# A change to a kernel

A Trainium2 kernel in raw Bass. Each change is traced through the code before it is run; then its result is given, and at the end why.

## The inputs

From the reference program:

~~~python
kernel_name = 'mk_macaron_d2_jaxref_r8_9ea11f'
~~~

The reference program's inputs, by name, type and shape:

~~~text
L0_attn_x: float32 [16, 512, 128]
L0_attn_W_qkv: float32 [384, 128]
L0_attn_W_o: float32 [128, 128]
L0_ffn_base_w: float32 [128, 128]
L0_ffn_base_b: float32 [128]
L0_ffn_gate_w: float32 [10, 128]
L0_ffn_lora_A: float32 [8, 16, 128]
L0_ffn_lora_B: float32 [8, 128, 16]
L1_attn_Wq: float32 [128, 128]
L1_attn_Wf: float32 [128, 128]
L1_attn_Wi: float32 [128, 128]
L1_attn_Wo: float32 [128, 128]
L1_ffn_g_shared: float32 [128]
L1_ffn_W1_s: float32 [2, 128, 512]
L1_ffn_b1_s: float32 [2, 512]
L1_ffn_W2_s: float32 [2, 512, 128]
L1_ffn_b2_s: float32 [2, 128]
L1_ffn_g_routed: float32 [128]
L1_ffn_W1_r: float32 [8, 128, 512]
L1_ffn_b1_r: float32 [8, 512]
L1_ffn_W2_r: float32 [8, 512, 128]
L1_ffn_b2_r: float32 [8, 128]
L1_ffn_centroids: float32 [128, 8]
~~~

## The kernel

This version passes the check below. Parts that the changes do not touch are left out, as marked.

~~~python
from contextlib import ExitStack
import numpy as np
import concourse.bass as bass
from concourse import mybir
ALU = mybir.AluOpType
ACT = mybir.ActivationFunctionType
AX = mybir.AxisListType
F32 = mybir.dt.float32
F32R = mybir.dt.float32r
BF16 = mybir.dt.bfloat16
U32 = mybir.dt.uint32
I32 = mybir.dt.int32
P = 128
NB, SEQ, D = 16, 512, 128
# ... lines 15 to 21 left out
def along(ap, axis, count):
    a = ap.unsqueeze(axis)
    shape = list(a.shape)
    shape[axis] = count
    return a.broadcast_to(shape)
# ... lines 27 to 32 left out
class Experts:
    E, E_S, E_R, HID = 10, 2, 8, 512
    JOBS = 2 * E
    RING = 5
    C = HID // P
    ROW = 4 * HID + 8
    BLOCK = 512
    TOKENS = NB * SEQ
    REGION = TOKENS + BLOCK
    BLOCKS = 2 * TOKENS // BLOCK + E_R - 1
    LINE = D + 4
    def __init__(self, nc, ctx, w):
# ... lines 45 to 47 left out
        self.packed = nc.dram_tensor("experts_packed", (self.E, P, self.ROW), F32R, kind="Internal").ap()
        self.slots = nc.dram_tensor("experts_slots", (self.E_R * self.REGION + self.BLOCK, self.LINE), F32,
                                    kind="Internal").ap()
        self.answers = nc.dram_tensor("experts_answers", (2 * self.TOKENS, D), F32, kind="Internal").ap()
        self.gk = sb("gk", [P, TILES, 2])
        self.cent = sb("cent", [P, self.E_R])
        self.before = sb("before", [P, P], BF16)
        self.ones = sb("ones", [P, P], BF16)
        self.table = sb("table", [P, w["route"].shape[1]])
        at = 0
        def part(width):
            nonlocal at
            at += width
            return self.table[:, at - width:at]
# ... lines 62 to 67 left out
        self.block = part(self.BLOCKS)
# ... lines 69 to 77 left out
        def sem(n):
            self.sems.append(own.enter_context(nc.semaphore(f"experts_{n}")))
            return self.sems[-1]
# ... lines 81 to 87 left out
    def load(self, sp):
# ... lines 89 to 95 left out
        for job in range(self.JOBS):
            r, e, at = job % R, job % self.E, 2 * H * (job // self.E)
            sp.wait_ge(self.low_ready, job + 1)
            sp.dma_start(self.packed[e, :, at:at + H].bitcast(F32),
                         self.high[:, r, :].bitcast(F32)).then_inc(self.stored[r], 16)
            sp.dma_start(self.packed[e, :, at + H:at + 2 * H].bitcast(F32),
# ... lines 102 to 108 left out
    def split_high(self, act, r, i):
        job = i * self.RING + r
        act.wait_ge(self.raw_in[r], i * 16 + 16)
        if not isinstance(i, int) or i > 0:
# ... lines 113 to 123 left out
def lora_moe_stage(nc, m, name, w, x_dram=None, experts=None):
# ... lines 125 to 128 left out
    with ExitStack() as ctx:
# ... lines 130 to 132 left out
        def sem(n):
            sems.append(ctx.enter_context(nc.semaphore(f"{name}_{n}")))
            return sems[-1]
# ... lines 136 to 181 left out
        jobs_of = lambda k: ((0, 1, 2), (3, 4))[k] if experts is not None else ()
        if experts is not None:
# ... lines 184 to 187 left out
        def _(sp):
            if x_dram is not None:
# ... lines 190 to 196 left out
            if x_dram is not None:
# ... lines 198 to 202 left out
            if experts is not None:
                experts.load(sp)
        n_weights = 16 * (7 if x_dram is not None else 5)
# ... lines 206 to 213 left out
        is_first = lambda n: isinstance(n, int) and n == 0
        is_last = lambda n: isinstance(n, int) and n == PASSES - 1
        @block.gpsimd
        def _(pool):
# ... lines 218 to 224 left out
            def body(k, i):
# ... lines 226 to 230 left out
                pool.tensor_tensor(x, x, along(bias[:, :], 1, G), ALU.add).then_inc(biased, 1)
# ... lines 232 to 236 left out
        def _(act):
# ... lines 238 to 244 left out
            def copy(to, psum, ready, n):
                for f, half in enumerate(HALVES):
                    act.wait_ge(psum, n * 2 + (f + 1))
                    act.activation(to[:, half.start:half.stop, :], ps_T[:, half.start:half.stop, :],
# ... lines 249 to 267 left out
            if experts is not None:
# ... lines 269 to 272 left out
        def _(pe):
            def turn(n):
                for f, half in enumerate(HALVES):
# ... lines 276 to 279 left out
            def first_products(k, n):
                for f, half in enumerate(HALVES):
# ... lines 282 to 291 left out
            def outputs(k, n):
                if not is_first(n):
                    pe.wait_ge(x_done, n)
                for f, half in enumerate(HALVES):
# ... lines 296 to 316 left out
        def _(dve):
            def moments(n):
                if x_dram is not None:
                    dve.wait_ge(x_in, n * 16 + 16)
                if not is_first(n):
                    dve.wait_ge(rstd_ready, n)
                for t in range(G):
                    dve.bn_stats(stats[:, t, :], x_of[:, n * G + (t + m.first), :])
                dve.drain()
                for t in range(G):
                    dve.bn_aggr(mv[:, t, :], stats[:, t, :])
                dve.drain()
                dve.tensor_scalar(minus_mean[:, :], mv[:, :, 0], -1.0, None, ALU.mult)
                dve.tensor_scalar(var_eps[:, :], mv[:, :, 1], LN_EPS, None, ALU.add).then_inc(var_ready, 1)
            def shift_gates(n):
                dve.wait_ge(zg_ready, n + 1)
                dve.tensor_reduce(gmax[:, :], ps_zg[:, :, P:P + E_ALL], AX.X, ALU.max)
                dve.drain()
                dve.tensor_tensor(gexp[:, :, :], ps_zg[:, :, P:P + E_ALL], along(gmax[:, :], 2, E_ALL),
                                  ALU.subtract).then_inc(gates_shifted, 1)
            def weigh(n):
                dve.wait_ge(gates_exp, n + 1)
                dve.memset(den[:, :], 0.0)
                for t in range(G):
                    dve.max(top[:, t, :], gexp[:, t, :])
                dve.drain()
                for t in range(G):
                    dve.max_index(idx[:, t, :], top[:, t, :], gexp[:, t, :])
                dve.drain()
                dve.tensor_copy(idxf[:, :, :], idx[:, :, 0:2])
                dve.drain()
                dve.scalar_tensor_tensor(out=tw[:, :, :], in0=idxf[:, :, :], scalar=float(E_TRUE),
                                         in1=top[:, :, 0:2], op0=ALU.is_lt, op1=ALU.mult)
                iota = along(m.iota8[:, :], 1, G)
                for k, hot in enumerate((hot0, hot1)):
                    dve.tensor_tensor(hot[:, :, :], iota, along(idxf[:, :, k], 2, E_TRUE), ALU.is_equal)
                dve.drain()
                dve.tensor_tensor(den[:, :], tw[:, :, 0], tw[:, :, 1], ALU.add)
                dve.drain()
                dve.scalar_tensor_tensor(out=den[:, :], in0=den[:, :], scalar=0.0, in1=den[:, :],
                                         op0=ALU.is_le, op1=ALU.add)
                dve.drain()
                dve.reciprocal(rden[:, :], den[:, :])
                dve.drain()
                dve.scalar_tensor_tensor(out=tw[:, :, :], in0=tw[:, :, :], scalar=2.0,
                                         in1=along(rden[:, :], 2, 2), op0=ALU.mult, op1=ALU.mult)
                dve.drain()
                for k, hot in enumerate((hot0, hot1)):
                    dve.tensor_tensor(hot[:, :, :], hot[:, :, :], along(tw[:, :, k], 2, E_TRUE), ALU.mult)
                dve.drain()
                dve.tensor_tensor(ew[:, :, :], hot0[:, :, :], hot1[:, :, :], ALU.add)
                dve.drain()
                if not is_first(n):
                    dve.wait_ge(zwT_psum, n * 2)
                dve.tensor_tensor(zw[:, :, :].rearrange("p t (e r) -> p t e r", r=RANK),
                                  ps_zg[:, :, 0:P].rearrange("p t (e r) -> p t e r", r=RANK),
                                  along(ew[:, :, :], 3, RANK), ALU.mult).then_inc(zw_ready, 1)
            def residual(n):
                x = x_of[:, bass.ds(n * G + m.first, G), :]
                dve.wait_ge(biased, n + 1)
                dve.wait_ge(y_ready, n + 1)
                dve.scalar_tensor_tensor(out=x, in0=ps_y, scalar=0.5, in1=x, op0=ALU.mult,
                                         op1=ALU.add).then_inc(x_done, 1)
            def body(k, i):
                n = i * 2 + k
                if not is_last(n):
                    moments(n + 1)
                shift_gates(n)
                weigh(n)
                if not is_first(n):
                    residual(n - 1)
            if x_dram is not None:
                dve.memset(m.minus_half[:, :], -0.5)
                dve.memset(m.half[:, :], 0.5)
                dve.memset(x_of[:, 0:m.first, :], 0.0)
                dve.memset(x_of[:, m.first + TILES:m.first + TILES + 2 * NT, :], 0.0)
            moments(0)
            dve.wait_ge(weights_in, n_weights)
            dve.tensor_scalar(bias[:, :], bias[:, :], 0.5, None, ALU.mult)
            dve.drain()
            steps(dve, body)
            residual(PASSES - 1)
        running.close()
        retire(nc, sems + (experts.sems if experts is not None else []))
def attention_stage(nc, m, name, w):
# ... lines 402 to 409 stand in the diff
    HALF = H // 2
    side_of = lambda h: h % 2
    FILLS = ([(w, (h,)) for w in range(2) for h in range(4)] + [(2, (0, 2)), (2, (1, 3)), (3, (0, 2, 4, 6)), (3, (1, 3, 5, 7))]
             + [(w, (h,)) for w in range(2) for h in range(4, 8)] + [(2, (4, 6)), (2, (5, 7))])
    SCORES = [FILLS[l ^ 1] for l in range(len(FILLS))]
    RING = len(FILLS)
    UNITS = 2 * RING
    W_AT = ((6, 10, 13), (17, 21, 23))
    W_TILES = ((0,), (1,), (2, 3))
    W_FILLS = ((4, 8, 12), (16, 20, 22))
    WIDE = 10
    width_of = lambda w: (NT - w) * P
    E_MAXIMA, E_LAST_O, E_TOKENS, E_OUT, E_TURN, E_Q, E_K, E_V, E_HALF = 2, 4, 7, 9, 11, 13, 16, 20, 25
    A_TOKENS, A_TURN, A_V = 8, 12, 22
    V_MAXIMA, V_LAST_O, V_NORM, V_OUT, V_Q, V_K, V_HALF, V_HALF_READ = 3, 5, 6, 10, 14, 17, 22, 26
    E_O, A_O, V_O = (21, 30, 41), (15, 25, 37), (23, 32, 43)
    V_W = 32
    with ExitStack() as ctx:
        sems = []
        def sb(n, shape, dt=F32):
            return ctx.enter_context(nc.sbuf_tensor(f"{name}_{n}", shape, dt))
        def sem(n):
            sems.append(ctx.enter_context(nc.semaphore(f"{name}_{n}")))
            return sems[-1]
        w_proj = sb("w_proj", [P, 4, P])
        w_v = sb("w_v", [P, P])
        w_o = sb("w_o", [P, P])
        cos = sb("cos", [P, N])
        sin = sb("sin", [P, N])
        ident_b = sb("ident_b", [P, P], BF16)
        mask_qk = sb("mask_qk", [P, 2, P + ROWS], BF16)
        mask_kq = sb("mask_kq", [P, 2, P + ROWS], BF16)
        stats = sb("stats", [P, NT, 6])
        mv = sb("mv", [P, NT, 2])
        var_eps = sb("var_eps", [P, NT])
        rstd = sb("rstd", [P, NT])
        xn = sb("xn", [P, NT, P])
# ... lines 447 to 452 stand in the diff
        ks = [sb(f"ks{k}", [P, H // 2, N], BF16) for k in range(2)]
        v_aug = [sb(f"v_aug{k}", [P, NT, H, V_W]) for k in range(2)]
        rowmax = sb("rowmax", [P, NT, H])
        mparts = [sb(f"mparts{f}", [P, NT, P], BF16) for f in range(2)]
        mT = [sb(f"mT{f}", [3 * HALF, N], BF16) for f in range(2)]
        probs = sb("probs", [P, RING, N])
        oT = sb("oT", [P, N])
        inv = sb("inv", [P, NT, 4])
        o_tok = sb("o_tok", [P, NT, P])
        o_tokT = sb("o_tokT", [P, N])
        junk = sb("junk", [P, 4])
        weights_in = sem("weights_in")
        stacks_set = [sem(f"stacks_set{k}") for k in range(2)]
        var_ready = sem("var_ready")
        rstd_ready = sem("rstd_ready")
        xn_ready = sem("xn_ready")
        xT_psum = sem("xT_psum")
        xT_ready = sem("xT_ready")
# ... lines 471 to 477 stand in the diff
        stack_in = [sem(f"stack_in{f}") for f in range(2)]
        score_psum = sem("score_psum")
        max_read = sem("max_read")
        mparts_ready = sem("mparts_ready")
        mT_psum = sem("mT_psum")
        mT_ready = sem("mT_ready")
        m_in = [sem(f"m_in{f}") for f in range(2)]
        exp_psum = sem("exp_psum")
        exp_ready = sem("exp_ready")
        pv_done = sem("pv_done")
        o_read = sem("o_read")
        oT_psum = sem("oT_psum")
        o_norm = sem("o_norm")
        o_tokT_psum = sem("o_tokT_psum")
        o_tokT_ready = sem("o_tokT_ready")
        out_psum = sem("out_psum")
        x_done = sem("x_done")
        ps_exp = [m.psum[:, 0, :], m.psum[:, 1, :]]
        ps_score = [m.psum[:, 2, :], m.psum[:, 3, :]]
        ps_o = [m.psum[:, 4, :], m.psum[:, 5, :]]
        is_first = lambda n: isinstance(n, int) and n == 0
        score_bank = lambda n, j: (ps_score + ps_exp)[j % 4] if is_first(n) else ps_score[j % 2]
        ps_a, ps_b = m.psum[:, 6, :], m.psum[:, 7, :]
        tiles = lambda bank: bank.rearrange("p (t c) -> p t c", c=P)
# ... lines 502 to 508 stand in the diff
        @block.sync
        def _(sp):
# ... lines 511 to 544 stand in the diff
            sp.wait_ge(m_in[1], 32 * NB)
        def set_stacks(engine, k):
            for r in range(2):
                engine.memset(ks[k][r * ROWS + ROWS // 2:(r + 1) * ROWS, :, :], -1.0).then_inc(stacks_set[k], 1)
        def set_values(engine, k):
            engine.memset(v_aug[k][:, :, :, :], 0.0).then_inc(stacks_set[k], 1)
            engine.drain()
            engine.memset(v_aug[k][:, :, :, DH:DH + 1], 1.0).then_inc(stacks_set[k], 1)
        @block.gpsimd
        def _(pool):
            def inverse_std(count):
                pool.wait_ge(var_ready, count)
                pool.tensor_tensor(rstd[:, :], var_eps[:, :], m.minus_half[:, 0:NT], ALU.pow).then_inc(rstd_ready, 1)
            def split(count, copied, sides=(0, 1)):
# ... lines 559 to 567 stand in the diff
                    pool.tensor_tensor(part[:, 1, :], r[:, :], part[:, 0, :], ALU.subtract)
# ... lines 569 to 577 stand in the diff
            inverse_std(2)
            split(1, None, (1,))
            set_values(pool, 1)
            split(2, 1)
            with pool.Fori(0, BODIES) as i:
                for k in range(2):
                    inverse_std(i * 2 + (k + 3))
                    split(i * 2 + (k + 3), i * 2 + (k + 2))
        @block.scalar
        def _(act):
            def turn(count):
                act.wait_ge(xT_psum, count)
                act.activation(xT[:, :], ps_a, ACT.Copy).then_inc(xT_ready, 1)
            def read_v(count):
                act.wait_ge(v_psum, count)
                act.activation(v_new[:, :, :], tiles(ps_a), ACT.Copy).then_inc(v_read, 1)
            act.activation(junk[:, 2:3], m.half[:, 0:1], ACT.Exp).then_inc(exp_ready, 1)
            act.activation(junk[:, 3:4], m.half[:, 0:1], ACT.Exp).then_inc(exp_ready, 1)
            act.activation(junk[:, 1:2], m.half[:, 0:1], ACT.Exp).then_inc(o_read, 1)
            act.drain()
            def values(k):
                act.activation(v_aug[k][:, :, :, 0:DH], v_new[:, :, :].rearrange("p t (h d) -> p t h d", d=DH),
                               ACT.Copy).then_inc(v_ready, 1)
            for s in range(2):
                turn(s + 1)
                read_v(s + 1)
                act.drain()
                if s == 0:
                    act.wait_ge(stacks_set[0], 4)
                    values(0)
            act.wait_ge(stacks_set[1], 4)
            def end_of(s):
                act.wait_ge(pv_done, s * GROUPS + 2)
                act.wait_ge(oT_psum, s * 4 + 1)
                act.activation(oT[:, :], ps_o[1], ACT.Copy).then_inc(o_read, 1)
            def tokens_of(s):
                act.wait_ge(o_tokT_psum, s + 1)
                act.activation(o_tokT[:, :], ps_a, ACT.Copy).then_inc(o_tokT_ready, 1)
            with act.Fori(0, BODIES) as i:
                for k in range(2):
                    s = i * 2 + k
                    def read_o(g):
                        act.wait_ge(pv_done, s * GROUPS + (g + 3))
                        act.wait_ge(oT_psum, s * 4 + (g + 2))
                        act.activation(oT[:, :], ps_o[g % 2], ACT.Copy).then_inc(o_read, 1)
                    for j in range(UNITS):
                        f, (kt, heads) = j // RING, FILLS[j % RING]
                        n = len(heads) * width_of(kt)
                        act.wait_ge(exp_psum, s * UNITS + (j + 1))
                        if j % RING == 0:
                            act.wait_ge(pv_done, s * GROUPS + (2 * f + 1))
                        if j % RING == WIDE:
                            act.wait_ge(pv_done, s * GROUPS + (2 * f + 2))
                        act.activation(probs[:, j % RING, 0:n], ps_exp[j % 2][:, 0:n], ACT.Exp,
                                       scale=SCALE).then_inc(exp_ready, 1)
                        if j == 1:
                            end_of(s)
                        if j == 2:
                            values(1 - k)
                        if j == A_TOKENS:
                            tokens_of(s)
                        if j == A_TURN:
                            turn(s + 3)
                        if j == A_V:
                            read_v(s + 3)
                        if j in A_O:
                            read_o(A_O.index(j))
            end_of(NB)
            tokens_of(NB)
        @block.tensor
        def _(pe):
            def turn(count):
                pe.wait_ge(xn_ready, count)
                for t in range(NT):
                    last = pe.transpose(ps_a[:, t * P:(t + 1) * P], xn[:, t, :], m.ident[:, :])
                last.then_inc(xT_psum, 1)
            def project(side, count):
                if side == 0:
                    pe.wait_ge(xT_ready, count)
                    pe.wait_ge(x_done, count)
                else:
                    pe.wait_ge(rope_read, count * 4 - 2)
                pe.matmul(ps_a, w_proj[:, 2 * side, :], xT[:, :], start=True, stop=True)
                pe.matmul(ps_b, w_proj[:, 2 * side + 1, :], xT[:, :], start=True, stop=True).then_inc(proj_psum, 1)
# ... lines 662 to 667 left out
            def products(out, stationary, moving, k, rows, fill, base, tile_of, spread_of):
                w, heads = fill
                n, r = width_of(w), side_of(heads[0])
                for a, hh in enumerate(heads):
                    at = (base + hh) // 2
                    last = pe.matmul(out[:, a * n:(a + 1) * n], stationary[k][r * ROWS:r * ROWS + rows, at, tile_of(w)],
                                     moving[k][r * ROWS:r * ROWS + rows, at, spread_of(w)], start=(a == 0), stop=False)
            def mask(out, table, fill, part, at):
                w, heads = fill
                n, r = width_of(w), side_of(heads[0])
                tile = out[:, 0:len(heads) * n].rearrange("p (a c) -> p a c", c=n)[:, :, at:at + ROWS]
                rows = slice(r * ROWS, (r + 1) * ROWS)
                return pe.matmul(tile, table[rows, part, 0:P], along(table[rows, part, P:P + ROWS], 1, len(heads)),
# ... lines 681 to 684 left out
            later = lambda w: slice(w * P, N)
            def score_free(n, j):
                if not is_first(n):
                    pe.wait_ge(max_read, n * UNITS + (j + 1))
                elif j >= 4:
                    pe.wait_ge(max_read, j - 1)
                if j % RING == 0:
                    pe.wait_ge(stack_in[j // RING], n * (16 * BLOCKS) + 16 * BLOCKS)
            def score_products(k, n, j):
                products(score_bank(n, j), qs, ks, k, K_QK, SCORES[j % RING], HALF * (j // RING), last_tile, first_keys)
            def score_mask(n, j, part):
                fill = SCORES[j % RING]
                last = mask(score_bank(n, j), mask_qk, fill, part, width_of(fill[0]) - P + part * ROWS)
# ... lines 698 to 734 left out
            for j in range(UNITS):
# ... lines 736 to 741 left out
            for s in range(NB):
                k = s % 2
                def exponent_free(j):
                    pe.wait_ge(exp_ready, s * UNITS + (j + 1))
                    if j % RING == 0:
                        pe.wait_ge(m_in[j // RING], s * 32 + 32)
                def exponent_products(j):
                    products(ps_exp[j % 2], ks, qs, k, K_ALL, FILLS[j % RING], HALF * (j // RING), own_tile, later)
                def exponent_mask(j, part):
                    last = mask(ps_exp[j % 2], mask_kq, FILLS[j % RING], part, part * ROWS)
                    if part == 1:
                        last.then_inc(exp_psum, 1)
                def weigh(of_s, g, piece):
                    f, of = g // 2, g % 2
                    pe.wait_ge(exp_ready, of_s * UNITS + (2 + f * RING + W_FILLS[of][piece]))
# ... lines 757 to 760 left out
                    for kt in W_TILES[piece]:
                        n = width_of(kt)
                        fills = {h: (l, a * n) for l, (w, heads) in enumerate(FILLS) if w == kt
                                 for a, h in enumerate(heads)}
                        for hh in range(4):
                            l, at = fills[4 * of + hh]
                            last = pe.matmul(ps_o[g % 2][32 * hh:32 * hh + 32, kt * P:N],
                                             v_aug[of_s % 2][:, kt, 4 * g + hh, :], probs[:, l, at:at + n],
# ... lines 769 to 771 left out
                weigh_at = {f * RING + W_AT[of][piece]: (2 * f + of, piece) for f in range(2) for of in range(2)
# ... lines 773 to 782 left out
                for j in range(UNITS):
# ... lines 784 to 792 left out
                    if s > 0 and j + UNITS in weigh_at:
                        weigh(s - 1, *weigh_at[j + UNITS])
# ... lines 795 to 821 left out
        def _(dve):
# ... lines 823 to 836 left out
            def rotate(side, count, tables=(0, 1)):
                if 0 in tables:
                    dve.wait_ge(proj_psum, count * 2 + (side - 1))
                    if not isinstance(count, int) or count > 1:
                        dve.wait_ge(rot_used, count * 2 + (side - 3))
                    dve.tensor_tensor(rot[side][:, :], ps_a, cos[:, :], ALU.mult).then_inc(rope_read, 1)
                if 1 in tables:
                    dve.tensor_tensor(rot_sin[side][:, :], ps_b, sin[:, :], ALU.mult).then_inc(rope_read, 1)
            def row_max(n, j):
                f, (w, heads) = j // RING, SCORES[j % RING]
                h = f * HALF + side_of(heads[0]) * HALF // 2 + heads[0] // 2
                dve.wait_ge(score_psum, n * UNITS + (j + 1))
# ... lines 849 to 851 left out
            def split_maxima(f):
                r = rowmax[:, :, f * HALF:(f + 1) * HALF].rearrange("p t (r h) -> p t r h", r=2)
                part = [mparts[f][:, :, 0:3 * HALF].rearrange("p t (r a h) -> p t r a h", r=2, a=3)[:, :, :, a, :]
# ... lines 855 to 863 left out
            def read_maxima(f, n):
                dve.wait_ge(mT_psum, n * 2 + (f + 1))
                dve.tensor_copy(mT[f][:, :], ps_mT[0:3 * HALF]).then_inc(mT_ready, 1)
            def normalise(o, channels, count):
                dve.wait_ge(oT_psum, count)
                dve.reciprocal(inv[:, :, :], o[:, :, :, DH])
                dve.drain()
                dve.tensor_tensor(o_tok[:, :, channels].rearrange("p t (h d) -> p t h d", d=DH),
                                  o[:, :, :, 0:DH], along(inv[:, :, :], 3, DH), ALU.mult).then_inc(o_norm, 1)
            o_heads = tiles(ps_b).rearrange("p t (h c) -> p t h c", c=V_W)
            channels_of = lambda g: slice(4 * DH * g, 4 * DH * (g + 1))
# ... lines 875 to 882 left out
            for f in range(2):
                dve.memset(mparts[f][:, :, 3 * HALF:P], 0.0)
# ... lines 885 to 897 left out
            for j in range(UNITS):
                row_max(0, j)
                if j == UNITS // 2 - 1:
# ... lines 901 to 903 left out
            with dve.Fori(0, BODIES) as i:
                for k in range(2):
                    s = i * 2 + k
                    for j in range(UNITS):
# ... lines 908 to 934 left out
def expert_stage(nc, m, name, ex, out=None):
    G = NT
    S = TILES // G
    N = G * P
    E_S, E_R, C, HID = ex.E_S, ex.E_R, ex.C, ex.HID
    SHARED = S * E_S
    BLOCKS = ex.BLOCKS
    UNITS = SHARED + BLOCKS
# ... lines 943 to 945 left out
    PASS = 8
# ... lines 947 to 960 left out
    misc_count = {(kind, n): k for k, (_, kind, n) in enumerate(misc)}
    assert len({u for u, _, _ in misc}) == len(misc) and totals_at < SHARED
    with ExitStack() as ctx:
# ... lines 964 to 966 left out
        def sem(n):
            sems.append(ctx.enter_context(nc.semaphore(f"{name}_{n}")))
            return sems[-1]
# ... lines 970 to 983 left out
        xT = sb("xT", [P, 2, N])
        xTh = sb("xTh", [P, X_RING, N], F32R)
        xTl = sb("xTl", [P, X_RING, N], F32R)
# ... lines 987 to 1008 left out
        per_block = sb("per_block", [P, 3, BLOCKS, E_R])
        expert_at = sb("expert_at", [P, BLOCKS])
        rows_before = sb("rows_before", [P, BLOCKS])
        valid = sb("valid", [P, BLOCKS])
        jump = sb("jump", [P, 2 * BLOCKS + E_R], I32)
        target = sb("target", [P, 3, G])
        out_row = sb("out_row", [P, OUT_RING, G], U32)
        h = sb("h", [P, 2, C, N])
        hh = sb("hh", [P, 2, C, N], F32R)
        hl = sb("hl", [P, 2, C, N], F32R)
        yT = sb("yT", [P, 2, N])
# ... lines 1020 to 1063 left out
        with nc.Block() as block:
            @block.sync
            def _(sp):
# ... lines 1067 to 1076 left out
                def lines_of(j):
# ... lines 1078 to 1080 left out
                    row = sp.value_load(jump[0:1, BLOCKS + j:BLOCKS + j + 1], min_val=0, max_val=E_R * ex.REGION)
# ... lines 1082 to 1088 left out
                for e in range(E_R):
                    row = sp.value_load(jump[0:1, 2 * BLOCKS + e:2 * BLOCKS + e + 1], min_val=0,
# ... lines 1091 to 1100 left out
                for j in range(W_RING, BLOCKS + 1):
                    if j < BLOCKS:
# ... lines 1103 to 1105 left out
                for k in range(ROW_RING):
                    sp.wait_ge(answered[k], len(range(k, BLOCKS, ROW_RING)) * G * 16)
                sp.wait_ge(shared_in, 16 * E_S)
                if out is not None:
                    out_view = out.rearrange("b (t p) d -> p (b t) d", p=P)
                    def answers_of(q):
                        for k in range(2):
                            at = k * ex.TOKENS + q * PASS * P
                            sp.dma_start(answers[:, q % 2, k, :, :],
                                         ex.answers[at:at + PASS * P, :].rearrange("(t p) d -> p t d", p=P)
# ... lines 1116 to 1126 left out
            def _(pool):
# ... lines 1128 to 1132 left out
                def scatter(g):
                    pool.wait_ge(rows_ready, g + 1)
                    for r in (2 * g, 2 * g + 1):
                        for t in range(G):
                            for k in range(2):
                                at = (r % 2) * G + t
                                pool.indirect_dma_start(
                                    out=ex.slots[:, :],
                                    out_offset=bass.IndirectOffsetOnAxis(ap=rows[:, g, k, at:at + 1], axis=0),
# ... lines 1142 to 1157 left out
                for u in range(UNITS):
# ... lines 1159 to 1165 left out
            def _(act):
# ... lines 1167 to 1215 left out
                for u in range(UNITS):
# ... lines 1217 to 1232 left out
                    else:
# ... lines 1234 to 1238 left out
                        if j + 2 < BLOCKS:
                            turned(S + j + 2)
                rows_out(BLOCKS - 2)
                evacuate(S + BLOCKS - 1)
                rows_out(BLOCKS - 1)
            @block.tensor
            def _(pe):
# ... lines 1246 to 1266 left out
                def rank(g):
# ... lines 1268 to 1273 left out
                    pe.matmul(out, ex.ones[:, :], along(counts[:, g % 2, :], 1, 2 * G), start=False,
# ... lines 1275 to 1318 left out
                for u in range(UNITS):
# ... lines 1320 to 1337 left out
                    else:
# ... lines 1339 to 1345 left out
                        if j + 2 < BLOCKS:
                            turn(S + j + 2)
                turn_out(S + BLOCKS - 2)
                down(UNITS - 1)
                turn_out(S + BLOCKS - 1)
            @block.vector
            def _(dve):
# ... lines 1353 to 1379 left out
                def scale_logits(r):
# ... lines 1381 to 1384 left out
                    dve.tensor_tensor(logit[:, half, :], ps_misc[:, 0:G * E_R].rearrange("p (t e) -> p t e", e=E_R),
                                      along(rms[:, r, :], 2, E_R), ALU.mult).then_inc(misc_used, 1)
                def best_two(g):
# ... lines 1388 to 1401 left out
                    dve.scalar_tensor_tensor(out=gk[:, g * 2 * G:(g + 1) * 2 * G, :], in0=top[:, :, 0:2], scalar=0.5,
                                             in1=along(ssum[:, :], 2, 2), op0=ALU.mult, op1=ALU.mult)
# ... lines 1404 to 1406 left out
                    for k in range(2):
                        dve.tensor_tensor(hot[:, k, :, :], along(m.iota8[:, :], 1, 2 * G), along(best[:, :, k], 2, E_R),
# ... lines 1409 to 1420 left out
                def places(g):
                    dve.wait_ge(misc_psum, misc_count["rank", g] + 1)
                    dve.tensor_tensor(place[:, :, :], ps_misc[:, 0:2 * G * E_R].rearrange("p (t e) -> p t e", e=E_R),
                                      along(ex.region, 1, 2 * G), ALU.add).then_inc(misc_used, 1)
# ... lines 1425 to 1431 left out
                def plan():
# ... lines 1433 to 1435 left out
                    dve.tensor_tensor(over[:, :, :], along(total[:, :], 2, 16), ex.steps, ALU.is_gt)
                    dve.tensor_tensor(jump[:, 2 * BLOCKS:2 * BLOCKS + E_R], total[:, :], ex.region, ALU.add)
# ... lines 1438 to 1440 left out
                    dve.tensor_tensor(upto[:, :, :], along(blocks[:, :], 1, E_R), ex.upto, ALU.mult)
# ... lines 1442 to 1445 left out
                    at = along(ex.block, 2, E_R)
                    dve.tensor_tensor(per_block[:, 0, :, :], at, along(block_end[:, :], 1, BLOCKS), ALU.is_ge)
                    dve.drain()
                    dve.tensor_reduce(expert_at[:, :], per_block[:, 0, :, :], AX.X, ALU.add)
                    dve.tensor_tensor(per_block[:, 1, :, :], along(block_start[:, :], 1, BLOCKS), at, ALU.subtract)
                    dve.drain()
                    dve.tensor_scalar(jump[:, 0:BLOCKS], expert_at[:, :], float(E_R - 1), None, ALU.min)
                    dve.tensor_tensor(per_block[:, 0, :, :], along(m.iota8[:, :], 1, BLOCKS), along(expert_at[:, :], 2, E_R),
# ... lines 1454 to 1457 left out
                    dve.tensor_tensor(per_block[:, 2, :, :], along(total[:, :], 1, BLOCKS), per_block[:, 0, :, :], ALU.mult)
# ... lines 1459 to 1463 left out
                    dve.scalar_tensor_tensor(out=jump[:, BLOCKS:2 * BLOCKS], in0=expert_at[:, :],
# ... lines 1465 to 1516 left out
                for u in range(UNITS):
# ... lines 1518 to 1538 left out
                    else:
# ... lines 1540 to 1543 left out
                        if j + 2 < BLOCKS:
                            low_input(S + j + 2)
                if out is not None:
# ... lines 1547 to 1549 left out
def gla_stage(nc, m, name, w, ex):
    DH = 8
    N = SEQ
    SCALE = DH ** -0.5
    DV_BANKS = 4
    TERMS = DH + 1
    with ExitStack() as ctx:
        def sb(n, shape, dt=F32):
            return ctx.enter_context(nc.sbuf_tensor(f"{name}_{n}", shape, dt))
        def sem(n):
            return ctx.enter_context(nc.semaphore(f"{name}_{n}"))
        w_qf = sb("w_qf", [P, 2 * P])
        w_i = sb("w_i", [P, P])
        select = sb("select", [P, DH, P], F32R)
        select_raw = sb("select_raw", [P, DH, P])
        w_orep = sb("w_orep", [P, DH, P])
# ... lines 1566 to 1572 left out
        xT = sb("xT", [P, N])
        dv = sb("dv", [P, N])
        dv_high = [sb(f"dv_high{k}", [P, N], F32R) for k in range(2)]
        dv_low = [sb(f"dv_low{k}", [P, N], F32R) for k in range(2)]
        xTk = [sb(f"xT{k}", [P, N]) for k in range(2)]
# ... lines 1578 to 1581 left out
        qT = [sb(f"qT{k}", [P, N]) for k in range(2)]
        pT = [sb(f"pT{k}", [P, N]) for k in range(2)]
        vT = [sb(f"vT{k}", [P, N]) for k in range(2)]
        answers = sb("answers", [P, 2, 2, NT, D])
        idle = sb("idle", [P, 2])
        state = [sb(f"state{k}", [P, TERMS, N]) for k in range(2)]
# ... lines 1588 to 1620 left out
        USES = DH + 2
# ... lines 1622 to 1625 left out
        def _(sp):
# ... lines 1627 to 1629 left out
            for s in range(NB):
                if s >= 2:
                    sp.wait_ge(x_ready, s - 1)
                for k in range(2):
                    at = k * ex.TOKENS + s * SEQ
                    sp.dma_start(answers[:, s % 2, k, :, :],
                                 ex.answers[at:at + SEQ, :].rearrange("(t p) d -> p t d", p=P)
# ... lines 1637 to 1640 left out
        def _(pool):
# ... lines 1642 to 1654 left out
            def sequence(i, k, more):
                for v in range(DH):
# ... lines 1657 to 1665 left out
                    pool.wait_ge(dv_used, (i * 2 + k) * TERMS + (DV_BANKS + v + 1))
# ... lines 1667 to 1738 left out
        def _(pe):
# ... lines 1740 to 1759 left out
            def output(k, s, tiles):
                if tiles[0] == 0:
                    pe.wait_ge(term_ready, s * DH + 1)
                    pe.wait_ge(dv_used, s * TERMS + DV_BANKS)
                    pe.wait_ge(o_used, s + 1)
                for t in tiles:
                    for v in range(TERMS):
                        last = pe.matmul(ps_o[:, t, :], state[1 - k][:, v, t * P:(t + 1) * P],
                                         w_orep[:, v, :] if v < DH else w_o[:, :], start=(v == 0), stop=(v == DH))
# ... lines 1769 to 1776 left out
            with pe.Fori(0, BODIES) as i:
                for k in range(2):
                    nxt = i * 2 + (k + 2)
                    s = i * 2 + k
                    def bank_of(use):
                        if use == 0:
                            pe.wait_ge(vT_ready, s + 1)
                        else:
                            pe.wait_ge(dv_used, s * TERMS + (DV_BANKS + use - 3))
                        return ps_dv[(k * USES + use) % DV_BANKS]
                    def scan_input(j):
# ... lines 1788 to 1790 left out
                        if j < DH:
# ... lines 1792 to 1808 left out
                    scan_input(DH)
            output(0, NB, (0, 1, 2, 3))
        @block.vector
        def _(dve):
# ... lines 1813 to 1827 left out
            def difference(k, count):
                dve.wait_ge(vT_ready, count)
                dve.tensor_scalar(dv[:, 0:1], vT[k][:, 0:1], -1.0, None, ALU.mult)
                dve.tensor_tensor(dv[:, 1:N], vT[k][:, 0:N - 1], vT[k][:, 1:N], ALU.subtract).then_inc(diff_ready, 1)
            def maxima(count):
                dve.wait_ge(qf_psum, count)
                dve.tensor_reduce(nmax[:, :], ps_qf, AX.X, ALU.max)
                dve.drain()
                dve.tensor_scalar(nmax[:, :], nmax[:, :], -1.0, None, ALU.mult).then_inc(nmax_ready, 1)
# ... lines 1837 to 1854 left out
            maxima(1)
            normalise(NT, 2)
            divide(1)
            with dve.Fori(0, BODIES) as i:
                for k in range(2):
                    nxt = i * 2 + (k + 2)
                    tile = (i * 2 + (k + 2)) * NT
                    def scan(v):
                        if v == 0:
                            dve.wait_ge(qpT_ready, i * 2 + (k + 1))
                        dve.wait_ge(dv_psum, (i * 2 + k) * TERMS + (v + 1))
# ... lines 1866 to 1872 left out
                    maxima(nxt)
# ... lines 1874 to 1882 left out
                    dve.wait_ge(dv_psum, (i * 2 + k) * TERMS + TERMS)
                    dve.tensor_tensor(state[k][:, DH, :], ps_dv[(k * USES + use_of(DH)) % DV_BANKS], vT[k][:, :],
# ... lines 1885 to 1907 left out
def layout(inputs):
# ... lines 1909 to 1931 left out
    c["route"] = np.concatenate([
# ... lines 1933 to 1938 left out
        rows(np.arange(Experts.BLOCKS))], axis=1).astype(np.float32)
    c["cent"] = a["L1_ffn_centroids"]
    c["gain"] = np.stack([a["L1_ffn_g_shared"]] * 2 + [a["L1_ffn_g_routed"]] * 8
# ... lines 1942 to 1944 left out
    c["select_v"] = np.stack([np.kron(np.eye(16), np.outer(np.eye(8)[v], np.ones(8))) for v in range(8)],
# ... lines 1946 to 1952 left out
    c["w_proj"] = np.stack([by_d(wq), by_d(swapped(wq)), by_d(wk), by_d(swapped(wk))], axis=1)
# ... lines 1954 to 1959 left out
    sin = np.stack([-np.sin(ang), np.sin(ang)], axis=1).reshape(8, SEQ)
# ... lines 1961 to 1975 left out
    pair = lambda a, b: np.tile(np.stack([np.concatenate(a, axis=1), np.concatenate(b, axis=1)], axis=1), (2, 1, 1)).astype(bf)
    c["mask_qk"] = pair((one, none, upper), (late, last, upper_all))
    c["mask_kq"] = pair((first, early, lower_all), (none, one, lower))
    return {k: f(v) for k, v in c.items()}
def kernel(**inputs):
# ... lines 1981 to 1984 left out
    c = {k[3:]: nc.dram_tensor(k, v.shape, mybir.dt.from_np(v.dtype), kind="ExternalInput").ap()
         for k, v in arrays.items()}
    nc.disable_value_cache = True
    out = nc.dram_tensor("out_0", (NB, SEQ, D), F32, kind="ExternalOutput").ap()
    build(nc, c, out)
    return run_bass_kernel_spmd(nc, [arrays], core_ids=[0]).results[0]["out_0"]
~~~

## The check

Each version is built for the chip and then run in the instruction-level simulator with its race detector on. The run must end, and the outputs must be finite and agree with the reference within bounds. A version can fail by a data race, a semaphore race, a deadlock, NaN or inf, wrong values, a read of memory that it has not written, or a refusal by the build. The simulator fills memory that was never written with NaN and refuses most reads of bytes that still belong to an earlier tile. The race detector takes semaphore waits and drains, with what follows from them, as order. Queue order serves between TensorE's matmuls and transposes, except in the row-tile case below; on another engine it does not order a compute instruction's write after an earlier compute instruction's read, whatever the distance. It also counts as data races, when nothing orders them, two engines on one PSUM bank and 32-partition quadrant, reads included; two matmuls from different row tiles of one tiling mode into one bank and quadrant; and two Pool instructions in which different Q7 cores both read or both write the same 16 partitions, the cores being counted from each operand's start partition. A wait on an engine's compute instruction covers its earlier compute instructions. Most reads of SBUF or PSUM bytes last written under another tensor's name are refused, padding included.

## Change 1, to the kernel above

~~~diff
--- before.py
+++ after.py
@@ -402,8 +402,9 @@
     H, DH = 16, 8
     N = SEQ
     SCALE = DH ** -0.5
-    PAIRS = ((0, 0), (0, 1), (1, 0), (0, 2), (2, 0), (1, 1))
-    K_QK = len(PAIRS) * DH
+    RUNS = ((0, 0, 3), (1, 3, 2), (2, 5, 1))
+    TERMS = 6
+    K_QK = TERMS * DH
     K_ALL = K_QK + 3
     ROWS = P // 2
     GROUPS = H // 4
@@ -447,6 +448,7 @@
         xT = sb("xT", [P, N])
         rot = [sb("q_rot", [P, N]), sb("k_rot", [P, N])]
         rot_sin = [sb("q_rot_sin", [P, N]), sb("k_rot_sin", [P, N])]
+        spread = nc.dram_tensor(f"{name}_spread", (2, 2, TERMS, 2, 2, DH, HALF // 2, N), BF16, kind="Internal").ap()
         parts = [sb("qparts", [P, 3, N], BF16), sb("kparts", [P, 3, N], BF16)]
         v_new = sb("v_new", [P, NT, P])
         qs = [sb(f"qs{k}", [P, H // 2, N], BF16) for k in range(2)]
@@ -471,7 +473,7 @@
         proj_psum = sem("proj_psum")
         rope_read = sem("rope_read")
         rot_used = sem("rot_used")
-        parts_ready = sem("parts_ready")
+        parts_out = [sem(f"parts_out{side}") for side in range(2)]
         v_psum = sem("v_psum")
         v_read = sem("v_read")
         v_ready = sem("v_ready")
@@ -502,7 +504,8 @@
         ps_mT = m.psum[:, 6, 0:N // 2].bitcast(BF16)
         x_of = m.x
         BODIES = NB // 2
-        BLOCKS = 2 * 2 * len(PAIRS)
+        BLOCKS = 2 * 2
+        PARTS = 16 * len(RUNS)
         N_WEIGHTS = 16 * 8
         running = ctx.enter_context(ExitStack())
         block = running.enter_context(nc.Block())
@@ -511,34 +514,47 @@
             for dst, src in ((w_proj, "w_proj"), (w_v, "w_v"), (w_o, "wo_T"), (cos, "cos"), (sin, "sin"),
                              (ident_b, "ident_b"), (mask_qk, "mask_qk"), (mask_kq, "mask_kq")):
                 sp.dma_start(dst[:], w[src]).then_inc(weights_in, 16)
+            def write(side, k, count):
+                sp.wait_ge(rot_used, count * 2 + (side - 1))
+                if not isinstance(count, int):
+                    for f in range(2):
+                        sp.wait_ge(stack_in[f], (count - 2) * (16 * BLOCKS))
+                for q_part, at, n in RUNS:
+                    to = spread[k, side, at:at + n].rearrange("n f r d a c -> (f r d a) n c")
+                    if side == 0:
+                        of = along(parts[0][:, q_part, :], 1, n)
+                    else:
+                        of = parts[1][:, 0:n, :]
+                    sp.dma_start(to, of).then_inc(parts_out[side], 16)
             def stack(f, k, count):
-                sp.wait_ge(parts_ready, count)
                 for side, stacks in enumerate((qs, ks)):
-                    for n, pair in enumerate(PAIRS):
-                        for r in range(2):
-                            at, of = r * ROWS + n * DH, f * ROWS + r * ROWS // 2
-                            sp.dma_start(stacks[k][at:at + DH, f * HALF // 2:(f + 1) * HALF // 2, :],
-                                         parts[side][of:of + ROWS // 2, pair[side], :]).then_inc(stack_in[f], 16)
+                    sp.wait_ge(parts_out[side], count * PARTS)
+                    for r in range(2):
+                        sp.dma_start(stacks[k][r * ROWS:r * ROWS + K_QK, f * HALF // 2:(f + 1) * HALF // 2, :],
+                                     spread[k, side, :, f, r].rearrange("n d a c -> n d (a c)")).then_inc(stack_in[f], 16)
             def maxima(f, k, n):
                 sp.wait_ge(mT_ready, n * 2 + (f + 1))
                 for r in range(2):
                     sp.dma_start(qs[k][r * ROWS + K_QK:r * ROWS + K_ALL, f * HALF // 2:(f + 1) * HALF // 2, :],
                                  mT[f][r * 3 * HALF // 2:(r + 1) * 3 * HALF // 2, :]).then_inc(m_in[f], 16)
-            sp.wait_ge(stacks_set[0], 4)
-            stack(0, 0, 1)
-            stack(1, 0, 1)
-            sp.wait_ge(stacks_set[1], 4)
-            stack(0, 1, 2)
-            maxima(0, 0, 0)
-            stack(1, 1, 2)
+            for k in range(2):
+                for side in range(2):
+                    write(side, k, k + 1)
+                sp.wait_ge(stacks_set[k], 4)
+                stack(0, k, k + 1)
+                if k == 1:
+                    maxima(0, 0, 0)
+                stack(1, k, k + 1)
             with sp.Fori(0, BODIES) as i:
                 for k in range(2):
-                    maxima(1, k, i * 2 + k)
+                    s = i * 2 + k
+                    maxima(1, k, s)
+                    write(0, k, s + 3)
+                    maxima(0, 1 - k, s + 1)
+                    write(1, k, s + 3)
                     for f in range(2):
-                        if f == 0:
-                            maxima(0, 1 - k, i * 2 + (k + 1))
-                        sp.wait_ge(exp_psum, (i * 2 + k) * UNITS + (f + 1) * UNITS // 2)
-                        stack(f, k, i * 2 + (k + 3))
+                        sp.wait_ge(exp_psum, s * UNITS + (f + 1) * UNITS // 2)
+                        stack(f, k, s + 3)
             for f in range(2):
                 sp.wait_ge(stack_in[f], 16 * BLOCKS * (NB + 2))
             sp.wait_ge(m_in[0], 32 * (NB + 1))
@@ -559,9 +575,8 @@
                 for side in sides:
                     part, r = parts[side], rot[side]
                     pool.wait_ge(rope_read, count * 4 + (side * 2 - 2))
-                    if side == 0 and copied is not None:
-                        for f in range(2):
-                            pool.wait_ge(stack_in[f], copied * (16 * BLOCKS))
+                    if copied is not None:
+                        pool.wait_ge(parts_out[side], copied * PARTS)
                     pool.tensor_tensor(part[:, 0, :], r[:, :], rot_sin[side][:, :], ALU.add)
                     pool.tensor_tensor(r[:, :], r[:, :], rot_sin[side][:, :], ALU.add)
                     pool.drain()
@@ -569,9 +584,6 @@
                     pool.tensor_tensor(r[:, :], r[:, :], part[:, 0, :], ALU.subtract)
                     pool.drain()
                     pool.tensor_tensor(part[:, 2, :], r[:, :], part[:, 1, :], ALU.subtract).then_inc(rot_used, 1)
-                    if side == 1:
-                        pool.drain()
-                        pool.memset(junk[:, 0:1], 0.0).then_inc(parts_ready, 1)
             inverse_std(1)
             set_values(pool, 0)
             split(1, None, (0,))
~~~

### Trace

1. The diff, in order.
- Constants: `PAIRS` (6 pairs) becomes `RUNS`; `TERMS = 6`; `K_QK` is 48 by both.
- New DRAM tensor `spread`, shape (2,2,6,2,2,8,4,512), BF16.
- Semaphore `parts_ready` goes; `parts_out[side]` comes.
- `BLOCKS` goes from 24 to 4 and `PARTS` = 48.
- SP: new `write`, `stack` rewritten, prologue and loop reordered.
- Pool `split`: the wait on `stack_in[0]` and `stack_in[1]` before side 0 is replaced by one on `parts_out[side]`; the `junk` memset goes.

2. Does the new order of terms change the product? Old pairs: (0,0),(0,1),(1,0),(0,2),(2,0),(1,1). The runs give q part 0 with k parts 0,1,2 at rows 0..2, q part 1 with k parts 0,1 at rows 3,4, and q part 2 with k part 0 at row 5. That is the same six pairs, permuted identically on both sides. The contraction sums over them, so only rounding order differs.

3. Layout. The old source partition was `f * ROWS + r * ROWS // 2` plus d*4+a, that is f*64+r*32+d*4+a. The destination merge `(f r d a)` has strides 32768, 16384, 2048 and 512, which combine into one step of 512 over 128 rows. The read `spread[k, side, :, f, r]` runs n, d, (a c): 6*8*2048 = 98304 elements. The destination is 48 partitions by 4 by 512 = 98304, with partition n*8+d, equal to the old `at`. The shapes differ but the counts match, as in the `maxima` DMA with 3x4x512 against 12x512. The q source repeats by a zero step; the Trainium skill (DMA rules for kernel authors) lets a source repeat, only a destination must not. Every row of the six terms is written before it is read.

4. Is each `write` fed by finished parts? `write` waits `rot_used` at count*2+side-1. For count 1 that is 1 and 2; for count 2 it is 3 and 4; for count 18 it is 35 and 36. Pool increments once per side per count, on the last subtraction, and the earlier parts are covered by it. This agrees for the first, middle and last trips.

5. Can Pool overwrite parts while `write` reads them? `split(2, 1)` waits `parts_out[side]` at 48 = three DMAs of count 1. The second three are issued only after `rot_used` 3 (or 4), hence after that 48 was seen. So 48 has one possible set of increments, and likewise 96 onward. SP's own waits at count*48 are equally well defined. Closed.

6. DRAM reuse. In the loop, `write(side, k, s + 3)` overwrites what `stack(f, k, s + 1)` read. It waits `stack_in[f]` at (s+1)*64. At s = 0 this is 64, at s = 15 it is 1024. All needed DMAs were issued earlier, so nothing waits for ever. The meaning of those values depends on step 8.

7. Does the SP order deadlock? In body s: `maxima(1)` is read around unit 3, q is rotated around `V_Q = 14`, k around 17, the half maxima are read around 26, and `write(1)` follows. The q write comes before the half maxima and needs only the q rotation and its split. Pool needs `parts_out` of the previous count, issued in the previous body. The stacks still follow `exp_psum` at s*32+16 and s*32+32. The final wait 64*18 matches 2+16 stacks. No cycle appears.

8. The removed Pool wait. Which increments can meet PE's `pe.wait_ge(stack_in[j // RING], n * (16 * BLOCKS) + 16 * BLOCKS)` at n = 0, value 64? Before, `stack(0,0,1)` gave 24*16 = 384. Then `stack(0,1,2)` waited `parts_ready` 2, produced only after Pool's `split(2, 1)` had waited `stack_in[0]` and `stack_in[1]` at 384. So the second stack could add nothing until the first had landed.

Now SP issues `stack(0,0,1)` (4 DMAs, 64), `stack(1,0,1)`, then `write(0,1,2)` and `write(1,1,2)`, the wait on `stacks_set[1]`, and `stack(0,1,2)`, another 4 DMAs on `stack_in[0]`. `write` skips its `stack_in` wait because count is the integer 2. The waits passed are `rot_used` 3 and 4, `stacks_set[1]` 4 and `parts_out` at 96. None waits for `stack_in[0]` at 64.

9. Is there an indirect chain? `rot_used` 3 needs Pool's split 2, which needs `parts_out` 48 (the writes, not the stack reads) and `rope_read` 6. That needs the projection of count 2, which waits `xT_ready` 2, `x_done` 2 and, for side 1, `rope_read`. None of these printed waits names `stack_in`. Only if PE put project(·, 2) after its own `score_free(0, 0)` would there be an order. PE's prologue order is left out. ACT performs both turns and both value reads ahead of its loop, and DVE's score maxima loop follows a separate setup block, which points to projection in the setup; it is not settled by printed lines.

Queue order gives no help: the Trainium skill's DMA page says completion is not FIFO per issuing engine, and that two DMAs in flight on one semaphore let a later one's early increments fill the count. Here 64 can be reached with, for example, 48 plus part of the first stack's last DMA and increments from the second stack. PE's wait for 64 could then be met by either set of increments.

10. Side f = 1 and steady state. `stack(1,1,2)` follows `maxima(0,0,0)`, which waits `mT_ready` 1; that covers the f = 0 scores, and whether PE has by then passed unit 16's wait lies in left-out lines. In the loop, `stack(0, k, s+3)` comes after `maxima(0, 1-k, s+1)`, whose `mT_ready` implies scores of s+1 and so `stack_in[0]` at (s+2)*64. That is ordered. The exposure is the prologue's `stack_in[0]`.

11. Weighing. Layout, term order, parts reuse and SP progress hold. The open fault is the shared `stack_in[0]` in the prologue: PE's wait for 64 may be met by increments of two stacks at once, since the Pool wait that separated them is gone. It exists on the order graph whatever the timing, and would be named as an ambiguous semaphore wait. The left-out PE prologue is the one place that could close it. The forecast is a semaphore race.

Verdict before the run: it fails with a semaphore race (chance of passing: 23 in 100).

### Result

The version failed with a semaphore race.

~~~text
SemaphoreRace: SP (I-1922) increments semaphore 133:attn_stack_in0 from 64 to 80 and is not ordered after PE (I-3448)'s wait for it >= 64, which can be met by SP (I-1901) (incremented it to 16), SP (I-1902) (incremented it to 32), SP (I-1904) (incremented it to 48), SP (I-1905) (incremented it to 64) and also by SP (I-1902) (incremented it to 32), SP (I-1904) (incremented it to 48), SP (I-1905) (incremented it to 64) and this update: on hardware the wait may pass after either.
~~~

## Trying a fix

Step 8 found this: the four updates to 64 are `stack(0, 0, 1)`, and the one from 64 to 80 opens `stack(0, 1, 2)`. Each stack must wait until its predecessor on `stack_in[f]` has landed; placing that in `stack` also covers `stack_in[1]` and the loop.

~~~diff
--- before.py
+++ after.py
@@ -528,4 +528,6 @@
                     sp.dma_start(to, of).then_inc(parts_out[side], 16)
             def stack(f, k, count):
+                if not isinstance(count, int) or count > 1:
+                    sp.wait_ge(stack_in[f], (count - 1) * (16 * BLOCKS))
                 for side, stacks in enumerate((qs, ks)):
                     sp.wait_ge(parts_out[side], count * PARTS)
~~~

Every increment of a later stack now follows all increments that PE's wait at 64, and its successors at multiples of 64, can count. The new wait names DMAs that SP has already issued, so it should not deadlock, and it makes the waits in `write` unambiguous too. The remaining risk is a data race or another semaphore race that the first message hid, perhaps in the left-out order of PE; passing is the likelier outcome. Chance of passing: 80 in 100.

The patched version passed the check.

The run confirms that the added wait cures the fault; the patched version was not run on a chip. It gives up any overlap of successive stacks on one `stack_in[f]`. "Each stack must wait" is too strong: order after PE's wait would also serve, and step 10 derives that for f = 0 in the loop. No run tested f = 1 or the loop alone. The `stack_in` waits left in `write` now repeat order that SP already has.

## Why change 1 failed

Between DMAs on one semaphore, an increment that a `>=` wait did not count is safe only if it is ordered after that wait or after the increments that the wait counted. Before the change, the chain through Pool's split and `parts_ready` gave the second. The new `parts_out[side]` waits prove that the copies to `spread` are done, but give the detector no order after the increments on `stack_in[0]` that PE's wait counts. Harm on a chip is not shown: the Trainium skill's DMA page describes stale reads when two DMAs in flight share one semaphore, but here SP has waited for the count-2 copies to `spread`, issued on its queue after the first stack, before it issues the second stack.

The trace in hindsight. The forecast was right. Step 8 decided it, by tracing what `parts_ready` had carried and finding no wait for 64 on `stack_in[0]` before the second stack. Two steps miscount the units, without effect on the forecast. `FILLS` has 8 + 4 + 8 + 2 = 22 entries, so `RING` is 22 and `UNITS` is 44. The `exp_psum` waits of step 7 are therefore at s*44+22 and s*44+44, not s*32+16 and s*32+32, and the second half's wait in step 10 is at unit 22, not unit 16. Step 9 inferred PE's left-out prologue order from the ACT and DVE code and left it open; the message settles that no order closed the gap. Step 10 left `stack_in[1]` in the prologue open and covered the loop only for f = 0. The first result settles neither, since its message names only `attn_stack_in0`, but the patched version's wait covers both values of f.

To carry over. When a change drops a wait on a semaphore, check every other wait on that semaphore: the dropped wait may also have kept the next batch of increments from starting before the previous batch landed, prologue included.
